# A change to a kernel

A Trainium2 kernel in raw Bass. Each change is traced through the code before it is run; then its result is given, and at the end why.

## The inputs

From the reference program:

~~~python
kernel_name = 'mk_flamingo_gated_d1_seqx_r8_ede1b4'
~~~

The reference program's inputs, by name, type and shape:

~~~text
x: float32 [8, 256, 128]
ctx_1024: float32 [8, 256, 128]
g_xattn: float32 [1]
g_ffn: float32 [1]
L0_ffn_gate_w: float32 [16, 128]
L0_ffn_gate_b: float32 [16]
L0_ffn_We1: float32 [16, 128, 64]
L0_ffn_be1: float32 [16, 64]
L0_ffn_We2: float32 [16, 64, 128]
L0_ffn_be2: float32 [16, 128]
L0_ffn_We3: float32 [16, 128, 64]
L0_ffn_be3: float32 [16, 64]
L0_ffn_ws1: float32 [128, 128]
L0_ffn_bs1: float32 [128]
L0_ffn_ws2: float32 [128, 128]
L0_ffn_bs2: float32 [128]
L0_ffn_ws3: float32 [128, 128]
L0_ffn_bs3: float32 [128]
~~~

## The kernel

This version passes the check below. Parts that the changes do not touch are left out, as marked.

~~~python
# ... lines 1 to 5 stand in the diff
F32 = mybir.dt.float32
F32R = mybir.dt.float32r
BF16 = mybir.dt.bfloat16
ALU = mybir.AluOpType
ACT = mybir.ActivationFunctionType
AX_X = mybir.AxisListType.X
P = 128
B, SEQ, D = 8, 256, 128
TPB = SEQ // P
TILES = B * TPB
H = 16
DH = D // H
UPB = 4
HPU = H // UPB
HALVES = 2
HPH = H // HALVES
QUAD = 32
BANK = 512
UNITS = B * UPB
EPS = 1e-5
MASKED = -1e30
ROWS = 64
QK = 6 * DH
R_SLOPE = QK
R_MAX = QK + 3
K_S = QK + 3
K_ST = QK + 5
E, GROUPS, TOPK = 16, 4, 2
INTER = 64
EPC = P // INTER
# ... lines 36 to 43 stand in the diff
C_END = C_LOWER + GROUPS * GROUPS
def to_bfloat16(v):
# ... lines 46 to 53 left out
    for part in range(3):
# ... lines 55 to 66 left out
def program(nc, x, ctx_in, g_xattn, g_ffn, gate_w, gate_b, We1, be1, We2, be2, We3, be3,
            ws1, bs1, ws2, bs2, ws3, bs3, const_in, spread_in, out):
    ctx = ExitStack()
    with ctx:
        def sb(name, shape, dt=F32):
            return ctx.enter_context(nc.sbuf_tensor(name, shape, dt))
        def sem(name):
            return ctx.enter_context(nc.semaphore(name))
        cst = sb("cst", [P, C_END])
        ident = cst[:, C_ID:C_ID + P]
        identb = sb("identb", [P, P], BF16)
        maskb = sb("maskb", [P, P], BF16)
        xs = sb("xs", [P, TILES, D])
# ... lines 80 to 102 left out
        gateb = sb("gateb", [P, E])
        gwr = sb("gwr", [E, D])
        gwT = sb("gwT", [P, 2, E], F32R)
        brow = sb("brow", [NB1, P])
        bcol = sb("bcol", [P, NB1])
        w13 = sb("w13", [P, 2, CH, P])
        w13h = sb("w13h", [P, 2, CH, P], F32R)
        w13l = sb("w13l", [P, 2, CH, P], F32R)
        w2 = sb("w2", [P, CH, D])
        be2f = sb("be2f", [3 * E, D])
        be2r = sb("be2r", [3 * E, D], F32R)
        spreadf = sb("spreadf", [2 * E, RCH * P])
        spreadr = sb("spreadr", [2 * E, RCH * P], F32R)
        stats2 = sb("stats2", [P, TILES, 6])
# ... lines 117 to 132 stand in the diff
        u = sb("u", [P, SLOTS, SEQ])
        hid = sb("hid", [P, SLOTS, SEQ])
        yT = sb("yT", [P, SEQ])
        outb = sb("outb", [P, TPB, D])
        def psum(name, banks=1):
            return ctx.enter_context(nc.psum_tensor(name, [P, banks, BANK], F32))
        bank_t, bank_t2, bank_s, bank_st, bank_av, bank_ot = (
# ... lines 140 to 152 stand in the diff
        ones_set = sem("ones_set")
        half_set = sem("half_set")
# ... lines 155 to 160 left out
        var_ready = sem("var_ready")
        rstd_ready = sem("rstd_ready")
# ... lines 163 to 169 stand in the diff
        s_done = sem("s_done")
        max_done = sem("max_done")
# ... lines 172 to 183 left out
        x1_ready = sem("x1_ready")
        stat2_done, aggr2_done, var2_ready = sem("stat2_done"), sem("aggr2_done"), sem("var2_ready")
        rstd2_ready = sem("rstd2_ready")
        wt_done = sem("wt_done")
        gw_hi, gw_ready = sem("gw_hi"), sem("gw_ready")
        w_hi, w_ready = sem("w_hi"), sem("w_ready")
        be2_hi, be2_ready = sem("be2_hi"), sem("be2_ready")
        small_ready = sem("small_ready")
        xh_ready = sem("xh_ready")
# ... lines 193 to 201 stand in the diff
        h_done = sem("h_done")
        c_done = sem("c_done")
# ... lines 204 to 215 left out
        def wait(eng, s, value):
            if not (isinstance(value, int) and value <= 0):
                eng.wait_ge(s, value)
        def back(b, j, steps, per):
            return b + (j - steps) // per, (j - steps) % per
        def exists(b):
            return not isinstance(b, int) or 0 <= b < B
# ... lines 223 to 257 left out
        def _(pool):
# ... lines 259 to 266 left out
                def copy(where, value):
                    return g.tensor_scalar(at(*where), value.unsqueeze(2).to_broadcast(
                        [P, TPB * HPH, where[2], DH]), 1.0, 1.0, ALU.mult, ALU.mult)
# ... lines 270 to 298 left out
            def body(b):
                for j in range(UPB):
                    if j == 0 and exists(b):
                        build_q(b, 1)
                        if exists(b + 1):
                            power(b + 1)
                    if j == 1 and exists(b + 1):
                        build_k(b + 1, 0)
                    if j == 2 and exists(b + 1):
                        build_q(b + 1, 0)
# ... lines 309 to 327 stand in the diff
                        continue
                    slot = k % SLOTS
                    pool.wait_ge(u_done, CH * b + k + 1)
                    pool.wait_ge(spread_out, RCH * b + k + 1)
                    wait(pool, w2_done, CH * b + k - SLOTS + 1)
                    g.tensor_tensor(hid[:, slot, :], u[:, slot, :], spreadc[:, slot, :], ALU.mult).then_inc(hid_done, 1)
            batches(pool, experts)
        @block.vector
        def _(dve):
# ... lines 337 to 339 left out
            def tiles(b):
                return bass.ds(TPB * b, TPB)
# ... lines 342 to 364 left out
            def make_qhat(b):
                dve.wait_ge(rstd_ready, b + 1)
                wait(dve, q_built, HALVES * b)
                for n in range(TPB):
                    last = v.tensor_scalar(qhat[:, :, n, :], xs[:, bass.ds(TPB * b + n, 1), :].rearrange(
                        "p n (f e) -> p (n f) e", f=HALVES), mv[:, n, 0:1], rstd[:, n:n + 1], ALU.subtract, ALU.mult)
                last.then_inc(qhat_ready, 1)
            def make_v(b, half):
                wait(dve, av_done, UPB * (b - 1) + 2 * half + 2)
                src = cs[:, tiles(b), :].rearrange("p n (f h d) -> p n f h d", f=HALVES, d=DH)
                v.tensor_copy(vcat[:, half, :, :, 0:DH], src[:, :, half, :, :]).then_inc(v_ready, 1)
            def second_q(b, j):
                n = UPB * b + j
                dve.wait_ge(t2_done, n + 1)
                wait(dve, st_done, 2 * n - 2)
                v.tensor_copy(q2T[:, j % 2, :, :], ps_t2).then_inc(q2_ready, 1)
            def maximum(b, j, a):
                dve.wait_ge(s_done, 2 * (UPB * b + j) + a + 1)
                v.tensor_reduce(negmax[:, j % 2, 0, 2 * a:2 * a + 2], bank_s[:, :, 0:P], AX_X, ALU.max, negate=True)
                v.tensor_reduce(negmax[:, j % 2, 1, 2 * a:2 * a + 2], bank_s[:, :, P:3 * P], AX_X, ALU.max,
                                negate=True).then_inc(max_done, 1)
# ... lines 386 to 391 stand in the diff
                    ob, oj = back(b, j, 4, UPB)
                    on = UPB * ob + oj
                    o = bank_ot[:, 0, 0:SEQ].rearrange("p (n h w) -> p n h w", n=TPB, w=QUAD)
                    if exists(b):
                        maximum(b, j, 0)
                    if exists(pb):
# ... lines 398 to 400 left out
                    if exists(b):
                        maximum(b, j, 1)
                        row_hi, row_lo = shift_rows(j)
                        dve.wait_ge(max_done, 2 * (UPB * b + j) + 2)
                        v.tensor_copy(row_hi, negmax[:, j % 2, :, :]).then_inc(chi_done, 1)
                    if exists(ob):
                        dve.wait_ge(ot_done, on + 1)
                        v.reciprocal(rsum[:, :, :], o[:, :, :, DH]).then_inc(recip_done, 1)
                    if exists(b):
                        dve.wait_ge(chi_done, UPB * b + j + 1)
                        v.tensor_tensor(row_lo, negmax[:, j % 2, :, :], row_hi, ALU.subtract).then_inc(c_ready, 1)
                    if exists(ob):
                        dve.wait_ge(recip_done, on + 1)
                        v.tensor_tensor(onorm[:, :, :].rearrange("p n (h d) -> p n h d", d=DH), o[:, :, :, 0:DH],
                                        rsum[:, :, :].unsqueeze(3).to_broadcast([P, TPB, HPU, DH]),
                                        ALU.mult).then_inc(o_read, 1)
                    if j == 0 and exists(b + 1):
                        make_stats(b + 1)
                    if j == 1 and exists(b + 1):
                        make_qhat(b + 1)
                    if j in (2, 3) and exists(b):
                        make_v(b, j - 2)
                    if exists(ob):
                        dve.wait_ge(o_read, on + 1)
# ... lines 425 to 430 stand in the diff
            v.memset(qrows[:, :, R_MAX:ROWS], 0.0)
            v.memset(krows[:, :, R_MAX:K_ST], 1.0)
# ... lines 433 to 440 left out
            for n in range(TPB):
                last = v.tensor_copy(kcat[:, :, n, :, R_SLOPE:R_MAX],
                                     cst[:, C_POS + n:C_POS + n + 1].unsqueeze(2).unsqueeze(3).to_broadcast(
                                         [P, HALVES, HPH, 3]))
            last.then_inc(rows_set, 1)
            v.tensor_copy(identb[:, :], ident)
            v.tensor_copy(maskb[:, :], cst[:, C_MASK:C_MASK + P]).then_inc(consts_set, 1)
            make_qhat(0)
            v.memset(vcat[:, :, :, :, :], 0.0).then_inc(rows_set, 1)
            dve.wait_ge(rows_set, 2)
# ... lines 451 to 565 stand in the diff
                    pb = b - 1
                    if k == 4 and exists(pb):
                        dve.wait_ge(yt_done, pb + 1)
                        v.scalar_tensor_tensor(outb[:, :, :], ps_yt.rearrange("p (n d) -> p n d", n=TPB), tg[:, 1:2],
                                               xs[:, tiles(pb), :], ALU.mult, ALU.add).then_inc(out_ready, 1)
# ... lines 571 to 577 left out
                    wait(dve, hid_done, RCH * ub + min(uk + 1, RCH))
                    target = u
                    if k == RCH:
                        target = hid
                        wait(dve, w2_done, c - SLOTS + 1)
# ... lines 583 to 588 stand in the diff
            s = nc.scalar
            act.dma_start(cst[:, :], const_in).then_inc(cst_in, 16)
            act.dma_start(gl[:, 0:1], g_xattn.rearrange("(a n) -> a n", a=1)).then_inc(gl_in, 16)
            act.dma_start(gl[:, 1:2], g_ffn.rearrange("(a n) -> a n", a=1)).then_inc(gl_in, 16)
            act.dma_start(gl[:, 2:2 + E], gate_b.rearrange("(a n) -> a n", a=1)).then_inc(gl_in, 16)
            act.wait_ge(gl_done, 1)
            s.activation(tg[:, :], bank_ot[:, 0, 0:2], ACT.Tanh)
            s.copy(gateb[:, :], bank_ot[:, 0, 2:2 + E]).then_inc(tg_ready, 1)
            def operands(b, j):
                n = UPB * b + j
                act.wait_ge(t_done, n + 1)
                wait(act, st_done, 2 * (n - UPB) + 2)
                s.copy(qkT[:, j, :, :], ps_t).then_inc(qk_ready, 1)
            def exponent(b, j, a):
                n = UPB * b + j
                act.wait_ge(st_done, 2 * n + a + 1)
                wait(act, av_done, n - 1)
                s.activation(prob[:, j % 2, 2 * a:2 * a + 2, :], bank_st[:, :, 0:3 * P], ACT.Exp).then_inc(exp_done, 1)
            def outputs(b, j):
                n = UPB * b + j
# ... lines 609 to 614 stand in the diff
                    nb, nj = back(b, j, -1, UPB)
                    eb, ej = back(b, j, 2, UPB)
                    ab, aj = back(b, j, 3, UPB)
                    if exists(eb):
                        exponent(eb, ej, 0)
                    if exists(b) and exists(nb):
                        operands(nb, nj)
                    if exists(eb):
# ... lines 623 to 648 stand in the diff
                    if not exists(b):
                        continue
                    c, slot = CH * b + k, k % SLOTS
                    act.wait_ge(h_done, c + 1)
                    wait(act, u_done, c - SLOTS + 1)
                    s.activation(s1[:, slot, :], ps_h[slot][:, 0:SEQ], ACT.Silu,
                                 bias=bcol[:, k:k + 1]).then_inc(silu_done, 1)
                    if k < RCH:
                        cb, ck = back(b, k, SLOTS, CH)
                        act.wait_ge(c_done, RCH * b + k + 1)
                        wait(act, hid_done, RCH * cb + min(ck + 1, RCH))
                        s.copy(spreadc[:, slot, :], ps_c[slot][:, 0:SEQ]).then_inc(spread_out, 1)
            batches(act, experts)
        @block.tensor
        def _(pe):
            mm, transpose = nc.tensor.matmul, nc.tensor.transpose
            mask = maskb[:, :].unsqueeze(1).to_broadcast([P, 2, P])
            eye = identb[:, :].unsqueeze(1).to_broadcast([P, 2, P])
            def transposed(b, j):
                n, half, first = UPB * b + j, j // 2, (j % 2) * HPU
# ... lines 669 to 712 left out
            def values(b, j):
                n, half, first = UPB * b + j, j // 2, (j % 2) * HPU
                pe.wait_ge(exp_done, 2 * n + 2)
                pe.wait_ge(v_ready, HALVES * b + half + 1)
                wait(pe, av_out, n)
# ... lines 718 to 721 left out
                for h in range(HPU):
                    last = mm(bank_av[h * QUAD:(h + 1) * QUAD, 0, P:SEQ], vcat[:, half, 1, first + h, :],
                              prob[:, j % 2, h, SEQ:3 * P], start=False, stop=True, skip_group_check=True,
                              tile_position=(0, h * QUAD))
                last.then_inc(av_done, 1)
            def outputs(b, j):
                n = UPB * b + j
                pe.wait_ge(av_out, n + 1)
                wait(pe, o_read, n)
# ... lines 731 to 736 stand in the diff
            pe.wait_ge(consts_set, 1)
            transposed(0, 0)
            def body(b):
                for j in range(UPB):
                    nb, nj = back(b, j, -1, UPB)
# ... lines 742 to 757 left out
                    if exists(b):
                        scores(b, j, 1)
                    if exists(eb):
# ... lines 761 to 801 stand in the diff
                wait(pe, spread_out, RCH * cb + min(ck + 1, RCH))
                wait(pe, u_done, CH * b + k - SLOTS + 1)
                for m in range(2):
                    target = ps_h[slot][:, m * SEQ:(m + 1) * SEQ]
                    mm(target, w13h[:, m, k, :], xTh[:, tokens], start=True, stop=False, skip_group_check=True)
# ... lines 807 to 812 stand in the diff
            def down(b, k):
                if k == 0:
                    wait(pe, y_out, b)
# ... lines 816 to 819 left out
                last = mm(ps_y, w2[:, k, :], hid[:, k % SLOTS, :], start=k == 0, stop=k == RCH, skip_group_check=True)
                if k == 0:
                    last = mm(ps_y, be2r[:, :], cT[:, bass.ds(SEQ * b, SEQ)], start=False, stop=False,
                              skip_group_check=True)
                last.then_inc(w2_done, 1)
            def experts(b):
                for k in range(CH):
# ... lines 827 to 829 left out
                    if k == 3 and exists(b - 1):
                        pe.wait_ge(y_out, b)
                        for n in range(TPB):
                            last = transpose(ps_yt[:, n * P:(n + 1) * P], yT[:, n * P:(n + 1) * P], ident)
# ... lines 834 to 839 stand in the diff
    import concourse.bacc as bacc
    from concourse import mybir
    from concourse.bass_utils import run_bass_kernel_spmd
# ... lines 843 to 857 left out
~~~

## The check

Each version is built for the chip and then run in the instruction-level simulator with its race detector on. The run must end, and the outputs must be finite and agree with the reference within bounds. A version can fail by a data race, a semaphore race, a deadlock, NaN or inf, wrong values, a read of memory that it has not written, or a refusal by the build. The simulator fills memory that was never written with NaN and refuses most reads of bytes that still belong to an earlier tile.

## Change 1, to the kernel above

~~~diff
--- before.py
+++ after.py
@@ -1,5 +1,4 @@
 from contextlib import ExitStack
-from itertools import count
 import numpy as np
 import concourse.bass as bass
 from concourse import mybir
@@ -36,8 +35,7 @@
 RCH = E // EPC
 CH = RCH + 1
 KEEP_GROUPS = 2
-GT = 4
-NG = TILES // GT
+CHOOSE_STEPS = 24
 SLOTS = 3
 NB1 = 2 * CH + 1
 C_ID, C_MASK, C_SLOPE, C_POS, C_E, C_LOWER = 0, P, 2 * P, 2 * P + 3 * H, 2 * P + 3 * H + TPB, 2 * P + 3 * H + TPB + E
@@ -117,16 +115,20 @@
         mv2 = sb("mv2", [P, TILES, 2])
         var2 = sb("var2", [P, TILES])
         rstd2 = sb("rstd2", [P, TILES])
-        xh = sb("xh", [P, 2, GT, D])
+        xh = sb("xh", [P, 2, TPB, D])
         xTh = sb("xTh", [P, B * SEQ], F32R)
         xTl = sb("xTl", [P, B * SEQ], F32R)
-        wide = sb("wide", [P, 9, TILES, E])
-        narrow = sb("narrow", [P, 8, TILES, GROUPS])
-        minmax = sb("minmax", [P, 2, TILES * GROUPS, 2])
-        rank = sb("rank", [P, 3, TILES, GROUPS, GROUPS])
-        one = sb("one", [P, 7, TILES])
-        c_hi = sb("c_hi", [P, TILES, E], F32R)
-        ccat = sb("ccat", [P, TILES, 3, E])
+        logT = sb("logT", [E, 2, SEQ])
+        wide = sb("wide", [P, 4, TILES, E])
+        one = sb("one", [P, 3, TILES])
+        choice = sb("choice", [P, 6, TPB, E])
+        narrow = sb("narrow", [P, 7, TPB * GROUPS])
+        minmax = sb("minmax", [P, 2, TPB * GROUPS, 2])
+        rank = sb("rank", [P, 3, TPB, GROUPS, GROUPS])
+        best = sb("best", [P, TPB])
+        first_of = sb("first_of", [P, TPB])
+        c_hi = sb("c_hi", [P, TPB, E], F32R)
+        ccat = sb("ccat", [P, TPB, 3, E])
         cT = sb("cT", [3 * E, B * SEQ], F32R)
         s1 = sb("s1", [P, SLOTS, SEQ])
         spreadc = sb("spreadc", [P, SLOTS, SEQ])
@@ -140,13 +142,13 @@
             psum("bank_t"), psum("bank_t2"), psum("bank_s", 2), psum("bank_st", 2), psum("bank_av"), psum("bank_ot"))
         ps_t = bank_t[:, 0, :].bitcast(BF16).rearrange("p (a n) -> p a n", a=2)
         ps_t2 = bank_t2[:, 0, 0:SEQ].bitcast(BF16).rearrange("p (a n) -> p a n", a=2)
-        ps_xt = [bank_t[:, 0, :], bank_t2[:, 0, :]]
-        ps_logit = bank_s[:, 0, 0:TILES * E].rearrange("p (n e) -> p n e", e=E)
-        ps_w = bank_s[:, 1, :]
-        ps_ct = [bank_av[0:3 * E, 0, :], bank_ot[0:3 * E, 0, :]]
+        ps_xt = [bank_t[:, 0, 0:SEQ], bank_t2[:, 0, 0:SEQ]]
+        ps_logT = bank_s[0:E, 0, 0:SEQ]
+        ps_logit = bank_s[:, 1, 0:TILES * E].rearrange("p (n e) -> p n e", e=E)
+        ps_w = bank_s[:, 1, TILES * E:]
         ps_h = [bank_t[:, 0, :], bank_t2[:, 0, :], bank_s[:, 0, :]]
         ps_c = [bank_s[:, 1, :], bank_st[:, 0, :], bank_st[:, 1, :]]
-        ps_y, ps_yt = bank_av[:, 0, 0:SEQ], bank_ot[:, 0, 0:SEQ]
+        ps_y, ps_yt, ps_ct = bank_av[:, 0, 0:SEQ], bank_ot[:, 0, 0:SEQ], bank_ot[0:3 * E, 0, SEQ:2 * SEQ]
         x0_in, xr_in, c0_in, cr_in, cst_in, gl_in = (
             sem(n) for n in ("x0_in", "xr_in", "c0_in", "cr_in", "cst_in", "gl_in"))
         small_in, w13_in, w2_in = sem("small_in"), sem("w13_in"), sem("w2_in")
@@ -163,7 +165,7 @@
         kin_ready = sem("kin_ready")
         qhat_ready = sem("qhat_ready")
         q_step, k_step = sem("q_step"), sem("k_step")
-        pool_passed, dve_passed = sem("pool_passed"), sem("dve_passed")
+        pool_passed, dve_passed, pe_passed = sem("pool_passed"), sem("dve_passed"), sem("pe_passed")
         q_built, k_built = sem("q_built"), sem("k_built")
         t_done = sem("t_done")
         qk_ready = sem("qk_ready")
@@ -193,9 +195,13 @@
         xt_done = sem("xt_done")
         xth_ready = sem("xth_ready")
         xtl_ready = sem("xtl_ready")
-        gate_done = sem("gate_done")
-        r_step = sem("r_step")
+        logT_done = sem("logT_done")
+        logT_out = sem("logT_out")
+        logit_done = sem("logit_done")
+        soft_step = sem("soft_step")
         logit_ready, e_ready = sem("logit_ready"), sem("e_ready")
+        soft_done = sem("soft_done")
+        choose_step = sem("choose_step")
         cc_ready = sem("cc_ready")
         ct_done = sem("ct_done")
         ct_ready = sem("ct_ready")
@@ -309,19 +315,26 @@
                     if j == 3 and exists(b + 1):
                         build_k(b + 1, 1)
             batches(pool, body)
-            for half in range(2):
-                part = slice(half * TILES // 2, (half + 1) * TILES // 2)
-                pool.wait_ge(var2_ready, half + 1)
+            def power2(b):
+                part = slice(TPB * b, TPB * (b + 1))
+                pool.wait_ge(var2_ready, b + 1)
                 g.tensor_tensor(rstd2[:, part], var2[:, part], minus_half[:, part], ALU.pow).then_inc(rstd2_ready, 1)
-            for m in range(2):
+            def low_weights(m):
                 pool.wait_ge(w_hi, m + 1)
                 g.tensor_tensor(w13l[:, m, :, :], w13[:, m, :, :], w13h[:, m, :, :].bitcast(F32),
                                 ALU.subtract).then_inc(w_ready, 1)
+            for b in range(4):
+                power2(b)
+            low_weights(0)
+            for b in range(4, B - 1):
+                power2(b)
+            low_weights(1)
             pool.wait_ge(be2_hi, 1)
             low = slice(2 * E, 3 * E)
             pool.wait_ge(w_ready, 2)
             g.tensor_tensor(be2r[low, :], be2f[low, :], be2r[low, :].bitcast(F32), ALU.subtract).then_inc(be2_ready, 1)
             pool.wait_ge(be2_ready, 1)
+            power2(B - 1)
             def experts(b):
                 for k in range(RCH):
                     if not exists(b):
@@ -386,6 +399,30 @@
             def shift_rows(j):
                 half, first = j // 2, (j % 2) * HPU
                 return [qcat[:, half, :, first:first + HPU, R_MAX + part] for part in range(2)]
+            def stats_2(b):
+                dve.wait_ge(x1_ready, UPB * (b + 1))
+                for t in range(TPB * b, TPB * (b + 1)):
+                    last = v.bn_stats(stats2[:, t, :], xs[:, t, :])
+                last.then_inc(stat2_done, 1)
+                dve.wait_ge(stat2_done, b + 1)
+                for t in range(TPB * b, TPB * (b + 1)):
+                    last = v.bn_aggr(mv2[:, t, :], stats2[:, t, :])
+                last.then_inc(aggr2_done, 1)
+                dve.wait_ge(aggr2_done, b + 1)
+                part = slice(TPB * b, TPB * (b + 1))
+                v.tensor_scalar(var2[:, part], mv2[:, part, 1], EPS, None, ALU.add).then_inc(var2_ready, 1)
+            def normalised(b):
+                dve.wait_ge(rstd2_ready, b + 1)
+                wait(dve, xt_done, b - 1)
+                for n in range(TPB):
+                    t = TPB * b + n
+                    last = v.tensor_scalar(xh[:, b % 2, n, :], xs[:, t, :], mv2[:, t, 0:1], rstd2[:, t:t + 1],
+                                           ALU.subtract, ALU.mult)
+                last.then_inc(xh_ready, 1)
+            def low(b):
+                dve.wait_ge(xth_ready, b + 1)
+                at = slice(SEQ * b, SEQ * (b + 1))
+                v.tensor_tensor(xTl[:, at], ps_xt[b % 2], xTh[:, at].bitcast(F32), ALU.subtract).then_inc(xtl_ready, 1)
             def body(b):
                 for j in range(UPB):
                     pb, pj = back(b, j, 1, UPB)
@@ -425,6 +462,32 @@
                         columns = slice(oj * HPU * DH, (oj + 1) * HPU * DH)
                         v.scalar_tensor_tensor(xs[:, tiles(ob), columns], onorm[:, :, :], tg[:, 0:1],
                                                xs[:, tiles(ob), columns], ALU.mult, ALU.add).then_inc(x1_ready, 1)
+                    if isinstance(b, int) and b == B - 1:
+                        stats_2(j)
+                    if isinstance(b, int) and b == B:
+                        if j == 0:
+                            normalised(0)
+                            dve.wait_ge(gw_hi, 1)
+                            v.tensor_tensor(gwT[:, 1, :], ps_w[:, 0:E], gwT[:, 0, :].bitcast(F32),
+                                            ALU.subtract).then_inc(gw_ready, 1)
+                            normalised(1)
+                            stats_2(4)
+                            low(0)
+                            stats_2(5)
+                        if j == 1:
+                            normalised(2)
+                            low(1)
+                            normalised(3)
+                            stats_2(6)
+                            low(2)
+                        if j == 2:
+                            normalised(4)
+                            low(3)
+                            normalised(5)
+                            low(4)
+                        if j == 3:
+                            normalised(6)
+                            low(5)
             make_kin(0)
             qrows = qcat[:, :, :, :, :].rearrange("p f n h r -> p (f n h) r")
             krows = kcat[:, :, :, :, :].rearrange("p f n h r -> p (f n h) r")
@@ -451,115 +514,122 @@
             v.memset(vcat[:, :, :, :, DH].rearrange("p f n h -> p (f n) h"), 1.0)
             dve.wait_ge(tg_ready, 1)
             batches(dve, body)
-            dve.wait_ge(x1_ready, UNITS)
-            for half in range(2):
-                part = range(half * TILES // 2, (half + 1) * TILES // 2)
-                for n in part:
-                    last = v.bn_stats(stats2[:, n, :], xs[:, n, :])
-                last.then_inc(stat2_done, 1)
-                dve.wait_ge(stat2_done, half + 1)
-                for n in part:
-                    last = v.bn_aggr(mv2[:, n, :], stats2[:, n, :])
-                last.then_inc(aggr2_done, 1)
-                dve.wait_ge(aggr2_done, half + 1)
-                v.tensor_scalar(var2[:, part.start:part.stop], mv2[:, part.start:part.stop, 1], EPS, None,
-                                ALU.add).then_inc(var2_ready, 1)
-            dve.wait_ge(gw_hi, 1)
-            v.tensor_tensor(gwT[:, 1, :], ps_w[:, 0:E], gwT[:, 0, :].bitcast(F32), ALU.subtract).then_inc(gw_ready, 1)
-            def low(gr):
-                dve.wait_ge(xth_ready, gr + 1)
-                at = slice(gr * GT * P, (gr + 1) * GT * P)
-                v.tensor_tensor(xTl[:, at], ps_xt[gr % 2], xTh[:, at].bitcast(F32), ALU.subtract).then_inc(xtl_ready, 1)
-            for gr in range(NG):
-                dve.wait_ge(rstd2_ready, gr * GT // (TILES // 2) + 1)
-                wait(dve, xt_done, gr - 1)
-                for n in range(GT):
-                    t = gr * GT + n
-                    last = v.tensor_scalar(xh[:, gr % 2, n, :], xs[:, t, :], mv2[:, t, 0:1], rstd2[:, t:t + 1],
-                                           ALU.subtract, ALU.mult)
-                last.then_inc(xh_ready, 1)
-                if gr > 0:
-                    low(gr - 1)
-            low(NG - 1)
-            shift, shifted, e_val, p_val, biased, limited, work, hot1, hot2 = (
-                [one[:, 0, :]] + [wide[:, n, :, :] for n in range(8)])
-            total, inv, best, first = (one[:, n, :] for n in range(1, 5))
-            per_e = [P, TILES, E]
+            shifted, e_val, p_val, biased = (wide[:, n, :, :] for n in range(4))
+            shift, total, inv = (one[:, n, :] for n in range(3))
+            def softmax_start(part, first, last):
+                n, m = slice(TPB * first, TPB * last), TPB * (last - first)
+                dve.wait_ge(logit_done, last)
+                v.tensor_reduce(shift[:, n], ps_logit[:, n, :], AX_X, ALU.max, negate=True).then_inc(soft_step, 1)
+                dve.wait_ge(soft_step, 4 * part + 1)
+                v.tensor_tensor(shifted[:, n, :], ps_logit[:, n, :], shift[:, n].unsqueeze(2).to_broadcast([P, m, E]),
+                                ALU.add).then_inc(logit_ready, 1)
+            def softmax_end(part, first, last):
+                n, m = slice(TPB * first, TPB * last), TPB * (last - first)
+                dve.wait_ge(e_ready, part + 1)
+                v.tensor_reduce(total[:, n], e_val[:, n, :], AX_X, ALU.add).then_inc(soft_step, 1)
+                dve.wait_ge(soft_step, 4 * part + 2)
+                v.reciprocal(inv[:, n], total[:, n]).then_inc(soft_step, 1)
+                dve.wait_ge(soft_step, 4 * part + 3)
+                v.tensor_tensor(p_val[:, n, :], e_val[:, n, :], inv[:, n].unsqueeze(2).to_broadcast([P, m, E]),
+                                ALU.mult).then_inc(soft_step, 1)
+                dve.wait_ge(soft_step, 4 * part + 4)
+                v.tensor_tensor(biased[:, n, :], p_val[:, n, :], gateb[:, :].unsqueeze(1).to_broadcast([P, m, E]),
+                                ALU.add).then_inc(soft_done, 1)
+            limited, top, numbered, hot1, hot2, weight = (choice[:, n, :, :] for n in range(6))
+            per_e, per_g = [P, TPB, E], [P, TPB, GROUPS, GROUPS]
+            descending = cst[:, C_E:C_E + E].unsqueeze(1).to_broadcast(per_e)
+            lower = cst[:, C_LOWER:C_LOWER + GROUPS * GROUPS].rearrange("p (g o) -> p g o", o=GROUPS).unsqueeze(
+                1).to_broadcast(per_g)
             def over_e(value):
                 return value.unsqueeze(2).to_broadcast(per_e)
-            step = count(1)
-            dve.wait_ge(gate_done, 1)
-            v.tensor_reduce(shift, ps_logit, AX_X, ALU.max, negate=True).then_inc(r_step, 1)
-            dve.wait_ge(r_step, next(step))
-            v.tensor_tensor(shifted, ps_logit, over_e(shift), ALU.add).then_inc(logit_ready, 1)
-            dve.wait_ge(e_ready, 1)
-            v.tensor_reduce(total, e_val, AX_X, ALU.add).then_inc(r_step, 1)
-            dve.wait_ge(r_step, next(step))
-            v.reciprocal(inv, total).then_inc(r_step, 1)
-            dve.wait_ge(r_step, next(step))
-            v.tensor_tensor(p_val, e_val, over_e(inv), ALU.mult).then_inc(r_step, 1)
-            dve.wait_ge(r_step, next(step))
-            v.tensor_tensor(biased, p_val, gateb[:, :].unsqueeze(1).to_broadcast(per_e), ALU.add).then_inc(r_step, 1)
-            dve.wait_ge(r_step, next(step))
-            quads = biased.rearrange("p n (g c) -> p (n g) c", c=E // GROUPS)
-            hi2, lo2 = minmax[:, 0, :, :], minmax[:, 1, :, :]
-            top1, mid1, mid2, top2, score, lack = (
-                narrow[:, n, :, :].rearrange("p n g -> p (n g)") for n in range(6))
-            v.tensor_tensor(hi2, quads[:, :, 0:2], quads[:, :, 2:4], ALU.max)
-            v.tensor_tensor(lo2, quads[:, :, 0:2], quads[:, :, 2:4], ALU.min).then_inc(r_step, 1)
-            dve.wait_ge(r_step, next(step))
-            v.tensor_tensor(top1, hi2[:, :, 0], hi2[:, :, 1], ALU.max)
-            v.tensor_tensor(mid1, hi2[:, :, 0], hi2[:, :, 1], ALU.min)
-            v.tensor_tensor(mid2, lo2[:, :, 0], lo2[:, :, 1], ALU.max).then_inc(r_step, 1)
-            dve.wait_ge(r_step, next(step))
-            v.tensor_tensor(top2, mid1, mid2, ALU.max).then_inc(r_step, 1)
-            dve.wait_ge(r_step, next(step))
-            v.tensor_tensor(score, top1, top2, ALU.add).then_inc(r_step, 1)
-            dve.wait_ge(r_step, next(step))
-            per_g = [P, TILES, GROUPS, GROUPS]
-            gs = narrow[:, 4, :, :]
-            other, own = gs.unsqueeze(2).to_broadcast(per_g), gs.unsqueeze(3).to_broadcast(per_g)
-            larger, equal, ahead = (rank[:, n, :, :, :] for n in range(3))
-            lower = cst[:, C_LOWER:C_LOWER + GROUPS * GROUPS].rearrange("p (g o) -> p g o", o=GROUPS)
-            v.tensor_tensor(larger, other, own, ALU.is_gt)
-            v.tensor_tensor(equal, other, own, ALU.is_equal).then_inc(r_step, 1)
-            dve.wait_ge(r_step, next(step))
-            v.tensor_tensor(ahead, equal, lower.unsqueeze(1).to_broadcast(per_g), ALU.mult).then_inc(r_step, 1)
-            dve.wait_ge(r_step, next(step))
-            v.tensor_tensor(equal, larger, ahead, ALU.add).then_inc(r_step, 1)
-            dve.wait_ge(r_step, next(step))
-            v.tensor_reduce(narrow[:, 5, :, :], equal, AX_X, ALU.add).then_inc(r_step, 1)
-            dve.wait_ge(r_step, next(step))
-            v.tensor_scalar(narrow[:, 6, :, :], narrow[:, 5, :, :], KEEP_GROUPS - 0.5, MASKED, ALU.is_gt,
-                            ALU.mult).then_inc(r_step, 1)
-            dve.wait_ge(r_step, next(step))
-            v.tensor_tensor(limited.rearrange("p n (g c) -> p (n g) c", g=GROUPS), quads,
-                            narrow[:, 6, :, :].rearrange("p n g -> p (n g)").unsqueeze(2).to_broadcast(
-                                [P, TILES * GROUPS, E // GROUPS]), ALU.add).then_inc(r_step, 1)
-            dve.wait_ge(r_step, next(step))
-            descending = cst[:, C_E:C_E + E].unsqueeze(1).to_broadcast(per_e)
-            for hot in (hot1, hot2):
-                v.tensor_reduce(best, limited, AX_X, ALU.max).then_inc(r_step, 1)
-                dve.wait_ge(r_step, next(step))
-                v.tensor_tensor(work, limited, over_e(best), ALU.is_equal).then_inc(r_step, 1)
-                dve.wait_ge(r_step, next(step))
-                v.tensor_tensor(shifted, work, descending, ALU.mult).then_inc(r_step, 1)
-                dve.wait_ge(r_step, next(step))
-                v.tensor_reduce(first, shifted, AX_X, ALU.max).then_inc(r_step, 1)
-                dve.wait_ge(r_step, next(step))
-                v.tensor_tensor(hot, over_e(first), descending, ALU.is_equal).then_inc(r_step, 1)
-                dve.wait_ge(r_step, next(step))
-                if hot is hot1:
-                    v.scalar_tensor_tensor(limited, hot1, MASKED, limited, ALU.mult, ALU.add).then_inc(r_step, 1)
-                    dve.wait_ge(r_step, next(step))
-            v.tensor_tensor(work, hot1, hot2, ALU.add).then_inc(r_step, 1)
-            dve.wait_ge(r_step, next(step))
-            v.tensor_tensor(shifted, work, p_val, ALU.mult).then_inc(r_step, 1)
-            dve.wait_ge(r_step, next(step))
-            v.tensor_copy(c_hi[:, :, :], shifted).then_inc(r_step, 1)
-            dve.wait_ge(r_step, next(step))
-            v.tensor_copy(ccat[:, :, 0:3:2, :], c_hi[:, :, :].bitcast(F32).unsqueeze(2).to_broadcast([P, TILES, 2, E]))
-            v.tensor_tensor(ccat[:, :, 1, :], shifted, c_hi[:, :, :].bitcast(F32), ALU.subtract).then_inc(cc_ready, 1)
+            def choose(b, part):
+                past = CHOOSE_STEPS * b
+                quads = biased[:, tiles(b), :].rearrange("p n (g c) -> p (n g) c", c=E // GROUPS)
+                hi2, lo2 = minmax[:, 0, :, :], minmax[:, 1, :, :]
+                top1, mid1, mid2, top2, score, ahead_of, out_of = (narrow[:, n, :] for n in range(7))
+                larger, equal, votes = (rank[:, n, :, :, :] for n in range(3))
+                if part == 0:
+                    v.tensor_tensor(hi2, quads[:, :, 0:2], quads[:, :, 2:4], ALU.max)
+                    v.tensor_tensor(lo2, quads[:, :, 0:2], quads[:, :, 2:4], ALU.min).then_inc(choose_step, 1)
+                    dve.wait_ge(choose_step, past + 1)
+                    v.tensor_tensor(top1, hi2[:, :, 0], hi2[:, :, 1], ALU.max)
+                    v.tensor_tensor(mid1, hi2[:, :, 0], hi2[:, :, 1], ALU.min)
+                    v.tensor_tensor(mid2, lo2[:, :, 0], lo2[:, :, 1], ALU.max).then_inc(choose_step, 1)
+                    dve.wait_ge(choose_step, past + 2)
+                    v.tensor_tensor(top2, mid1, mid2, ALU.max).then_inc(choose_step, 1)
+                    dve.wait_ge(choose_step, past + 3)
+                    v.tensor_tensor(score, top1, top2, ALU.add).then_inc(choose_step, 1)
+                if part == 1:
+                    gs = score.rearrange("p (n g) -> p n g", g=GROUPS)
+                    other, own = gs.unsqueeze(2).to_broadcast(per_g), gs.unsqueeze(3).to_broadcast(per_g)
+                    dve.wait_ge(choose_step, past + 4)
+                    v.tensor_tensor(larger, other, own, ALU.is_gt)
+                    v.tensor_tensor(equal, other, own, ALU.is_equal).then_inc(choose_step, 1)
+                    dve.wait_ge(choose_step, past + 5)
+                    v.tensor_tensor(votes, equal, lower, ALU.mult).then_inc(choose_step, 1)
+                    dve.wait_ge(choose_step, past + 6)
+                    v.tensor_tensor(equal, larger, votes, ALU.add).then_inc(choose_step, 1)
+                    dve.wait_ge(choose_step, past + 7)
+                    v.tensor_reduce(ahead_of.rearrange("p (n g) -> p n g", g=GROUPS), equal, AX_X,
+                                    ALU.add).then_inc(choose_step, 1)
+                if part == 2:
+                    dve.wait_ge(choose_step, past + 8)
+                    v.tensor_scalar(out_of, ahead_of, KEEP_GROUPS - 0.5, MASKED, ALU.is_gt,
+                                    ALU.mult).then_inc(choose_step, 1)
+                    dve.wait_ge(choose_step, past + 9)
+                    v.tensor_tensor(limited.rearrange("p n (g c) -> p (n g) c", g=GROUPS), quads, out_of.unsqueeze(
+                        2).to_broadcast([P, TPB * GROUPS, E // GROUPS]), ALU.add).then_inc(choose_step, 1)
+                    dve.wait_ge(choose_step, past + 10)
+                    v.tensor_reduce(best[:, :], limited, AX_X, ALU.max).then_inc(choose_step, 1)
+                    dve.wait_ge(choose_step, past + 11)
+                    v.tensor_tensor(top, limited, over_e(best[:, :]), ALU.is_equal).then_inc(choose_step, 1)
+                if part == 3:
+                    dve.wait_ge(choose_step, past + 12)
+                    v.tensor_tensor(numbered, top, descending, ALU.mult).then_inc(choose_step, 1)
+                    dve.wait_ge(choose_step, past + 13)
+                    v.tensor_reduce(first_of[:, :], numbered, AX_X, ALU.max).then_inc(choose_step, 1)
+                    dve.wait_ge(choose_step, past + 14)
+                    v.tensor_tensor(hot1, over_e(first_of[:, :]), descending, ALU.is_equal).then_inc(choose_step, 1)
+                    dve.wait_ge(choose_step, past + 15)
+                    v.scalar_tensor_tensor(limited, hot1, MASKED, limited, ALU.mult, ALU.add).then_inc(choose_step, 1)
+                if part == 4:
+                    dve.wait_ge(choose_step, past + 16)
+                    v.tensor_reduce(best[:, :], limited, AX_X, ALU.max).then_inc(choose_step, 1)
+                    dve.wait_ge(choose_step, past + 17)
+                    v.tensor_tensor(top, limited, over_e(best[:, :]), ALU.is_equal).then_inc(choose_step, 1)
+                    dve.wait_ge(choose_step, past + 18)
+                    v.tensor_tensor(numbered, top, descending, ALU.mult).then_inc(choose_step, 1)
+                    dve.wait_ge(choose_step, past + 19)
+                    v.tensor_reduce(first_of[:, :], numbered, AX_X, ALU.max).then_inc(choose_step, 1)
+                if part == 5:
+                    dve.wait_ge(choose_step, past + 20)
+                    v.tensor_tensor(hot2, over_e(first_of[:, :]), descending, ALU.is_equal).then_inc(choose_step, 1)
+                    dve.wait_ge(choose_step, past + 21)
+                    v.tensor_tensor(top, hot1, hot2, ALU.add).then_inc(choose_step, 1)
+                    dve.wait_ge(choose_step, past + 22)
+                    v.tensor_tensor(weight, top, p_val[:, tiles(b), :], ALU.mult).then_inc(choose_step, 1)
+                    dve.wait_ge(choose_step, past + 23)
+                    v.tensor_copy(c_hi[:, :, :], weight).then_inc(choose_step, 1)
+                if part == 6:
+                    dve.wait_ge(choose_step, past + 24)
+                    wait(dve, ct_done, b)
+                    v.tensor_copy(ccat[:, :, 0:3:2, :], c_hi[:, :, :].bitcast(F32).unsqueeze(2).to_broadcast(
+                        [P, TPB, 2, E]))
+                    v.tensor_tensor(ccat[:, :, 1, :], weight, c_hi[:, :, :].bitcast(F32), ALU.subtract).then_inc(cc_ready, 1)
+            stats_2(B - 1)
+            low(B - 2)
+            softmax_start(0, 0, B - 1)
+            normalised(B - 1)
+            softmax_end(0, 0, B - 1)
+            low(B - 1)
+            dve.wait_ge(soft_done, 1)
+            for part in range(3):
+                choose(0, part)
+            softmax_start(1, B - 1, B)
+            for part in range(3, 7):
+                choose(0, part)
+            softmax_end(1, B - 1, B)
+            dve.wait_ge(soft_done, 2)
             dve.wait_ge(small_ready, 1)
             def experts(b):
                 for k in range(CH):
@@ -583,6 +653,8 @@
                     v.scalar_tensor_tensor(target[:, k % SLOTS, :], ps_h[k % SLOTS][:, SEQ:2 * SEQ],
                                            bcol[:, CH + k:CH + k + 1], s1[:, k % SLOTS, :],
                                            ALU.add, ALU.mult).then_inc(u_done, 1)
+                    if exists(b + 1) and k < 7:
+                        choose(b + 1, k)
             batches(dve, experts)
         @block.scalar
         def _(act):
@@ -609,6 +681,17 @@
                 act.wait_ge(av_done, n + 1)
                 wait(act, ot_done, n - 1)
                 s.copy(avT[:, j % 2, :], bank_av[:, 0, 0:SEQ]).then_inc(av_out, 1)
+            def high(b):
+                act.wait_ge(xt_done, b + 1)
+                s.copy(xTh[:, SEQ * b:SEQ * (b + 1)], ps_xt[b % 2]).then_inc(xth_ready, 1)
+            def log_out(b):
+                act.wait_ge(logT_done, b + 1)
+                wait(act, logit_done, b - 1)
+                s.copy(logT[:, b % 2, :], ps_logT).then_inc(logT_out, 1)
+            def softmax_exp(part, first, last):
+                act.wait_ge(logit_ready, part + 1)
+                n = slice(TPB * first, TPB * last)
+                s.activation(wide[:, 1, n, :], wide[:, 0, n, :], ACT.Exp).then_inc(e_ready, 1)
             operands(0, 0)
             def body(b):
                 for j in range(UPB):
@@ -623,26 +706,48 @@
                         exponent(eb, ej, 1)
                     if exists(ab):
                         outputs(ab, aj)
+                    if isinstance(b, int) and b == B - 1 and j == 3:
+                        act.wait_ge(w13_in, 16 * 4)
+                        s.copy(w13h[:, 0, :, :], w13[:, 0, :, :]).then_inc(w_hi, 1)
+                    if isinstance(b, int) and b == B:
+                        if j == 0:
+                            act.wait_ge(wt_done, 1)
+                            s.copy(bcol[:, :], ps_w[:, E:E + NB1])
+                            s.copy(gwT[:, 0, :], ps_w[:, 0:E]).then_inc(gw_hi, 1)
+                            high(0)
+                            s.copy(w13h[:, 1, :, :], w13[:, 1, :, :]).then_inc(w_hi, 1)
+                        if j == 1:
+                            high(1)
+                            log_out(0)
+                            high(2)
+                            log_out(1)
+                            act.wait_ge(small_in, 16 * 10)
+                            s.copy(be2r[:, :], be2f[:, :]).then_inc(be2_hi, 1)
+                        if j == 2:
+                            high(3)
+                            log_out(2)
+                            high(4)
+                            log_out(3)
+                            s.copy(spreadr[:, :], spreadf[:, :]).then_inc(small_ready, 1)
+                        if j == 3:
+                            high(5)
+                            log_out(4)
+                            high(6)
+                            log_out(5)
             batches(act, body)
-            act.wait_ge(wt_done, 1)
-            s.copy(bcol[:, :], ps_w[:, E:E + NB1])
-            s.copy(gwT[:, 0, :], ps_w[:, 0:E]).then_inc(gw_hi, 1)
-            act.wait_ge(w13_in, 16 * 4)
-            for m in range(2):
-                s.copy(w13h[:, m, :, :], w13[:, m, :, :]).then_inc(w_hi, 1)
-            act.wait_ge(small_in, 16 * 10)
-            s.copy(be2r[:, :], be2f[:, :]).then_inc(be2_hi, 1)
-            s.copy(spreadr[:, :], spreadf[:, :]).then_inc(small_ready, 1)
-            for gr in range(NG):
-                act.wait_ge(xt_done, gr + 1)
-                s.copy(xTh[:, gr * GT * P:(gr + 1) * GT * P], ps_xt[gr % 2]).then_inc(xth_ready, 1)
-            act.wait_ge(logit_ready, 1)
-            s.activation(wide[:, 1, :, :], wide[:, 0, :, :], ACT.Exp).then_inc(e_ready, 1)
-            for gr in range(NG):
-                act.wait_ge(ct_done, gr + 1)
-                s.copy(cT[:, gr * GT * P:(gr + 1) * GT * P], ps_ct[gr % 2]).then_inc(ct_ready, 1)
+            log_out(B - 2)
+            softmax_exp(0, 0, B - 1)
+            high(B - 1)
+            log_out(B - 1)
+            softmax_exp(1, B - 1, B)
+            def weights_out(b):
+                act.wait_ge(ct_done, b + 1)
+                s.copy(cT[:, bass.ds(SEQ * b, SEQ)], ps_ct).then_inc(ct_ready, 1)
+            weights_out(0)
             def experts(b):
                 for k in range(CH):
+                    if k == 8 and exists(b) and exists(b + 1):
+                        weights_out(b + 1)
                     if k == 2 and exists(b - 1):
                         act.wait_ge(w2_done, CH * b)
                         s.activation(yT[:, :], ps_y, ACT.Identity, bias=bcol[:, 2 * CH:NB1]).then_inc(y_out, 1)
@@ -731,6 +836,32 @@
                 for t in range(TPB):
                     last = transpose(bank_ot[:, 0, t * P:(t + 1) * P], avT[:, j % 2, t * P:(t + 1) * P], ident)
                 last.then_inc(ot_done, 1)
+            def small_transposes():
+                pe.wait_ge(small_in, 16 * 10)
+                pe.wait_ge(max_done, 2 * UNITS)
+                transpose(ps_w[:, 0:E], gwr[:, :], ident[0:E, 0:E])
+                transpose(ps_w[:, E:E + NB1], brow[:, :], ident[0:NB1, 0:NB1]).then_inc(wt_done, 1)
+            def tokens_t(b):
+                pe.wait_ge(xh_ready, b + 1)
+                wait(pe, xtl_ready, b - 1)
+                for n in range(TPB):
+                    last = transpose(ps_xt[b % 2][:, n * P:(n + 1) * P], xh[:, b % 2, n, :], ident)
+                last.then_inc(xt_done, 1)
+            def logits(b):
+                pe.wait_ge(gw_ready, 1)
+                pe.wait_ge(xtl_ready, b + 1)
+                wait(pe, logT_out, b)
+                at = slice(SEQ * b, SEQ * (b + 1))
+                mm(ps_logT, gwT[:, 0, :], xTh[:, at], start=True, stop=False)
+                mm(ps_logT, gwT[:, 1, :], xTh[:, at], start=False, stop=False)
+                mm(ps_logT, gwT[:, 0, :], xTl[:, at], start=False, stop=True).then_inc(logT_done, 1)
+            def by_token(b):
+                pe.wait_ge(logT_out, b + 1)
+                if b == B - 1:
+                    pe.wait_ge(logit_ready, 1)
+                for n in range(TPB):
+                    last = transpose(ps_logit[:, TPB * b + n, :], logT[:, b % 2, n * P:(n + 1) * P], ident[0:E, 0:E])
+                last.then_inc(logit_done, 1)
             pe.wait_ge(ones_set, 1)
             pe.wait_ge(gl_in, 16 * 3)
             mm(bank_ot[:, 0, 0:2 + E], ones[:, :], gl[:, :], start=True, stop=True).then_inc(gl_done, 1)
@@ -761,41 +892,47 @@
                         scores_t(eb, ej, 1)
                     if exists(ab):
                         values(ab, aj)
+                    if isinstance(b, int) and b == B:
+                        if j == 0:
+                            small_transposes()
+                            tokens_t(0)
+                        if j == 1:
+                            tokens_t(1)
+                            logits(0)
+                            tokens_t(2)
+                            logits(1)
+                            by_token(0)
+                        if j == 2:
+                            tokens_t(3)
+                            logits(2)
+                            by_token(1)
+                            tokens_t(4)
+                            logits(3)
+                            by_token(2)
+                        if j == 3:
+                            tokens_t(5)
+                            logits(4)
+                            by_token(3)
+                            tokens_t(6)
+                            logits(5)
+                            by_token(4)
             batches(pe, body)
-            pe.wait_ge(small_in, 16 * 10)
-            transpose(ps_w[:, 0:E], gwr[:, :], ident[0:E, 0:E])
-            transpose(ps_w[:, E:E + NB1], brow[:, :], ident[0:NB1, 0:NB1]).then_inc(wt_done, 1)
-            def logits(gr):
-                pe.wait_ge(xtl_ready, gr + 1)
-                for t in range(gr * GT, (gr + 1) * GT):
-                    at = slice(t * P, (t + 1) * P)
-                    mm(ps_logit[:, t, :], xTh[:, at], gwT[:, 0, :], start=True, stop=False, skip_group_check=True)
-                    mm(ps_logit[:, t, :], xTh[:, at], gwT[:, 1, :], start=False, stop=False, skip_group_check=True)
-                    last = mm(ps_logit[:, t, :], xTl[:, at], gwT[:, 0, :], start=False, stop=True,
-                              skip_group_check=True)
-                return last
-            pe.wait_ge(gw_ready, 1)
-            for gr in range(NG):
-                pe.wait_ge(xh_ready, gr + 1)
-                wait(pe, xtl_ready, gr - 1)
-                for n in range(GT):
-                    last = transpose(ps_xt[gr % 2][:, n * P:(n + 1) * P], xh[:, gr % 2, n, :], ident)
-                last.then_inc(xt_done, 1)
-                if gr > 0:
-                    logits(gr - 1)
-            logits(NG - 1).then_inc(gate_done, 1)
-            pe.wait_ge(cc_ready, 1)
-            for gr in range(NG):
-                wait(pe, ct_ready, gr - 1)
-                for n in range(GT):
-                    last = transpose(ps_ct[gr % 2][:, n * P:(n + 1) * P],
-                                     ccat[:, gr * GT + n, :, :].rearrange("p c e -> p (c e)"), ident)
-                last.then_inc(ct_done, 1)
+            logits(B - 2)
+            by_token(B - 3)
+            by_token(B - 2)
+            tokens_t(B - 1)
+            logits(B - 1)
+            by_token(B - 1)
             pe.wait_ge(w_ready, 2)
             pe.wait_ge(be2_ready, 1)
             pe.wait_ge(small_ready, 1)
-            pe.wait_ge(ct_ready, NG)
+            pe.wait_ge(logit_ready, 2)
             pe.wait_ge(w2_in, 16 * 2)
+            def weights_t(b):
+                pe.wait_ge(cc_ready, b + 1).then_inc(pe_passed, 1)
+                for n in range(TPB):
+                    last = transpose(ps_ct[:, n * P:(n + 1) * P], ccat[:, n, :, :].rearrange("p c e -> p (c e)"), ident)
+                last.then_inc(ct_done, 1)
             def hidden(b, k):
                 slot, tokens = k % SLOTS, bass.ds(SEQ * b, SEQ)
                 cb, ck = back(b, k, SLOTS, CH)
@@ -807,6 +944,10 @@
                     mm(target, w13h[:, m, k, :], xTl[:, tokens], start=False, stop=False, skip_group_check=True)
                     last = mm(target, w13l[:, m, k, :], xTh[:, tokens], start=False, stop=True, skip_group_check=True)
                 last.then_inc(h_done, 1)
+                if isinstance(b, int) and b == 0 and k == 0:
+                    weights_t(0)
+                if k == 0:
+                    pe.wait_ge(ct_ready, b + 1).then_inc(pe_passed, 1)
                 if k < RCH:
                     mm(ps_c[slot][:, 0:SEQ], spreadr[:, k * P:(k + 1) * P], cT[0:2 * E, tokens],
                        start=True, stop=True).then_inc(c_done, 1)
@@ -834,6 +975,8 @@
                         last.then_inc(yt_done, 1)
                     if exists(db):
                         down(db, dk)
+                    if k == 7 and exists(b) and exists(b + 1):
+                        weights_t(b + 1)
             batches(pe, experts)
 def kernel(**inputs):
     import numpy as np
~~~

### Trace

1. The hunks in order.
   - `count` is no longer imported. `GT`, `NG` go and `CHOOSE_STEPS = 24` comes.
   - Buffers: `xh` is [P,2,2,D]; `logT`, `choice`, `best`, `first_of` are new; `wide`, `narrow`, `rank`, `ccat`, `c_hi` shrink.
   - PSUM: `ps_xt` is 256 columns of `bank_t`/`bank_t2`. `ps_logT` is `bank_s` bank 0. `ps_logit` and `ps_w` share `bank_s` bank 1. `ps_ct` joins `ps_yt` in `bank_ot`.
   - Semaphores: `logT_done`, `logT_out`, `logit_done`, `soft_step`, `soft_done`, `choose_step`, `pe_passed` replace `gate_done`, `r_step`.
   - Pool: `power2` per batch, interleaved with the low weights.
   - DVE: `stats_2`, `normalised`, `low` enter the attention tail; softmax comes in two parts; `choose` is split into seven parts inside `experts`.
   - ACT: `high`, `log_out`, weight copies in the tail; `weights_out` at k == 8.
   - PE: transposes and logits in the tail; `weights_t` in `hidden(0,0)` and at k == 7.

2. Names and extents. TILES*E = 256, so `ps_logit` takes columns 0..255 of bank 1. `ps_w` starts at 256 and needs E+NB1 = 16+19 = 35 columns. `ps_ct` is 48 partitions, columns 256..511. All fit a bank. `c_hi`, `choice` and the rest shrink or are small, so space closes. The printed users of `GT`, `NG`, `count`, `gate_done` and `r_step` are all removed; left-out lines cannot be checked.

3. Are attention banks free when the tail writes them? At body(8), j=0, `exists(b)` is false, so no new scores. `small_transposes` writes `bank_s` bank 1 after `max_done` reaches 2*UNITS = 64, the last reduce over both banks. `tokens_t(0)` writes `bank_t`; its last reader is ACT `operands(7,3)`. It waits `xh_ready` 1, issued by DVE after `maximum` of unit 31, which needed `s_done` from scores on that operand. `tokens_t(1)` writes `bank_t2`; the last `second_q` precedes `normalised(1)` on DVE, a strict FIFO engine per the Trainium skill's PSUM page, and `xh_ready` 2 is waited. Closed.

4. Bank 1 of `bank_s`. ACT copies `bcol` and `gwT[:, 0, :]`, then `gw_hi`. DVE waits `gw_hi` before reading `ps_w`, then `gw_ready`. PE `logits(0)` waits `gw_ready`, and `by_token(0)` follows it. So ACT, DVE and PE are serial there. Does DVE's read of tiles 0..13 meet `by_token(7)`? `softmax_start(0,0,7)` waits `logit_done` 7. `by_token(7)` has `pe.wait_ge(logit_ready, 1)`, raised after both DVE reads. The second read ends before `logit_ready` 2, waited before `ps_c[0]` takes that bank. Closed by the PSUM bank rule of the Trainium skill's PSUM page: every pair is ordered by a semaphore.

5. Bank 0: `logits(b)` runs three matmuls, start then two accumulating, with nothing between them in that bank. Stationary `gwT` is [128,16], moving `xTh` [128,256], output [16,256]: contraction 128, legal. The terms hi·hi, lo·hi, hi·lo match the removed ones. `wait(pe, logT_out, b)` guards the bank against ACT's read. `by_token` transposes [16,128] to [128,16] with `ident[0:E, 0:E]`.

6. Double buffers. `normalised(b)` waits `xt_done` b-1, meaning transposes of b-2 finished: slot b%2 is free. `tokens_t(b)` waits `xtl_ready` b-1: `low(b-2)` finished, and that waited `xth_ready`, so ACT finished too. `log_out(b)` waits `logit_done` b-1: `by_token(b-2)` finished. All three counts fit.

7. Does the tail deadlock? First trip, j=0:
   - PE `tokens_t(0)` needs `xh_ready` 1 from DVE `normalised(0)`; Pool gives `rstd2_ready` 1 from `var2_ready` 1, raised in DVE body(7).
   - DVE then needs `gw_hi` from ACT, after `wt_done` from PE, which is before `tokens_t(0)`.
   - `low(0)` needs `high(0)`, which needs `xt_done` 1. DVE raises `xh_ready` 2 before `low(0)`.

   At j=1: `tokens_t(2)` needs `normalised(2)` (`xt_done` 1, met). `logits(1)` needs `low(1)`, after `high(1)`, and `logT_out` 1. ACT order `high(1)`, `log_out(0)`, `high(2)`, `log_out(1)` matches PE's order.

8. Middle and last trips. j=2: `tokens_t(4)` needs `xh_ready` 5, so `rstd2_ready` 5; Pool has passed `low_weights(0)`, whose `w_hi` 1 comes from ACT in body(7). `log_out(2)` needs `logit_done` 1, done in j=1; `log_out(3)` needs 2, from `by_token(1)` earlier. j=3: `tokens_t(6)` needs `xtl_ready` 5, given by `low(4)` in j=2. `stats_2(6)` at j=1 wants `x1_ready` 28; unit 28 was finished at j=0. Post-loop: `stats_2(7)` wants 32, met at j=3.

9. After the loop. PE: `logits(6)`, `by_token(5)`, `by_token(6)` give `logit_done` 7, which DVE awaits after `low(6)`. ACT `log_out(6)` needs `logit_done` 5 (`by_token(4)`), met. `normalised(7)` needs `rstd2_ready` 8, after Pool's `low_weights(1)` (`w_hi` 2 in ACT j=0) and `be2_hi` (ACT j=1); neither needs the later DVE work. `softmax_end(0)` needs ACT `softmax_exp(0)`, placed before `high(7)`. `low(7)` then follows `high(7)`. `softmax_start(1)` needs `logit_done` 8; nothing on PE before it needs DVE beyond `xtl_ready` 8. Closed.

10. Counts. `soft_step`: start adds 1, end adds 3, waits 4*part+1..4. Parts run start 0, end 0, start 1, end 1: consistent. `choose_step`: parts 0..5 add four each, 24, with waits up to past+24 and past = 24*b. Single incrementing engine in each case.

11. `choose` operands. Part 0 for batch 0 follows `soft_done` 1; batch 7 needs `soft_done` 2, waited before `experts`. `wide[:, 1]` is `e_val`, written by ACT before `e_ready`. `equal` is overwritten only after `votes` has read it. `weight` and `c_hi` of b+1 are written in part 5, while part 6 of b read them. By k=5 DVE consumed `silu_done` of k=1, which ACT raises after waiting for `h_done` of k=1, and PE passed `ct_ready` b+1 in `hidden(b,0)` before that; so `cc_ready` of b has fired. Closed.

12. Experts loop, first trip: `hidden(0,0)` issues its matmuls, then `weights_t(0)` waits `cc_ready` 1, given by `choose(0,6)` before `experts`. ACT `weights_out(0)` stands before its loop, so `ct_ready` 1 arrives before `c_done`. Middle, b=3: DVE at k=6 runs `choose(4,6)` with `ct_done` 4 met, and raises `cc_ready` 5. PE at k=7 waits for it; DVE needs only `h_done` of k=6. ACT at k=8 waits `ct_done` 5. No cycle. Last, b=7: `exists(b + 1)` stops all three, provided the last batch is a Python int. `batches` is left out, but its bodies already depend on `exists(b + 1)` that way.

13. `bank_ot` shared by `ps_yt` and `ps_ct`: DVE reads `ps_yt` at k=4, before `choose` part 6 at k=6, and PE writes `ps_ct` only after that `cc_ready`. ACT's read ends with `ct_ready`, which PE awaits in `hidden(b+1,0)` before writing `ps_yt` at k=3. DVE's next read needs `yt_done`. `ccat` is rewritten after `wait(dve, ct_done, b)`. Closed.

14. Left open: issue points of the `w13_in` and `small_in` transfers, now awaited inside the attention tail, are left out. Their target buffers are their own, so nothing printed delays them. The riskiest new access is `by_token(7)` into the bank DVE reads, closed by `pe.wait_ge(logit_ready, 1)`. No fault was found; the forecast is a pass.

Verdict before the run: it passes the check (chance of passing: 83 in 100).

### Result

The version passed the check.

## Why change 1 passed

A near version failed with a data race:

~~~text
PsumBankConflict: PSUM bank conflict (core 0): DVE READ(bank_s) and the earlier Activation READ(bank_s) both use PSUM bank 3, partitions 0-31, and nothing orders them: the earlier instruction is Activation instruction #133 and engine DVE is only synchronized with Activation instructions through #132.
Prior Instruction I-1591 : ACT TensorCopy out=[dt.float32@bcol_set:[[19, 128], [1, 19]]] in=[dt.float32@bank_s_set+784:[[1024, 128], [1, 19]]] 
Current Instruction I-865 : DVE TensorTensor wait:S[gw_hi]>=1 out=[dt.float32r@gwT_set+16:[[32, 128], [1, 16]]] in=[dt.float32@bank_s_set+768:[[1024, 128], [1, 16]], dt.float32@gwT_set:[[32, 128], [1, 16]]] op=AluOpType.subtract  update:S[gw_ready]++1
~~~

From that version to this one:

~~~diff
--- before.py
+++ after.py
@@ -713,6 +713,6 @@
                         if j == 0:
                             act.wait_ge(wt_done, 1)
+                            s.copy(bcol[:, :], ps_w[:, E:E + NB1])
                             s.copy(gwT[:, 0, :], ps_w[:, 0:E]).then_inc(gw_hi, 1)
-                            s.copy(bcol[:, :], ps_w[:, E:E + NB1])
                             high(0)
                             s.copy(w13h[:, 1, :, :], w13[:, 1, :, :]).then_inc(w_hi, 1)
~~~

The place that could most easily break is bank 1 of `bank_s`. ACT reads it twice there, for `bcol` and for `gwT[:, 0, :]`, and DVE then reads it for the low part of `gwT`. DVE's only guard is `dve.wait_ge(gw_hi, 1)`. In the passing version the `bcol` copy comes first and the increment sits on the `gwT` copy after it. The Trainium skill's PSUM page calls ScalarE's queue strict FIFO and says an increment attached to an instruction fires on completion, so `gw_hi` covers both reads.

The near version put the `bcol` copy after the increment. Its message names that pair: ACT I-1591 writing `bcol_set` from `bank_s_set+784`, and DVE I-865 reading `bank_s_set+768`, both in PSUM bank 3. DVE was synchronized only through Activation #132, while the copy is #133. The columns differ (16 apart) and both are reads. The rule comes from the message and the PSUM page: two engines on one bank × quadrant must be ordered, reads included.

The page measured ScalarE read against VectorE read raising `PSUM_COLLISION` on trn2, so the near version risks harm on a chip (not run). `by_token(7)` against DVE is guarded by `pe.wait_ge(logit_ready, 1)`; no run removes that line.

The trace in hindsight. The forecast was right. Step 4 decided it: "ACT copies `bcol` and `gwT[:, 0, :]`, then `gw_hi`" is the order the near version broke. Step 12 is false in "DVE needs only `h_done` of k=6": the printed loop also has `wait(dve, hid_done, ...)`, and `choose(4,6)` waits for `ct_done` 4. Its finding of no cycle still agrees with the pass. Steps 3, 11, 12 and 14 lean on left-out lines: the scores, DVE's `silu_done` wait, `batches`, and the transfers behind `w13_in` and `small_in`. The pass settles those doubts for the simulator; it settles nothing about the chip.

To carry over. When a PSUM bank is handed from one engine to another by one semaphore, check that the increment sits on the first engine's last access to that bank, on a later compute instruction of that engine, or on or behind that engine's explicit drain after the access or its own wait for it, reads of other columns included among the accesses.
